# A change to a kernel

A Trainium2 kernel in raw Bass. Each change is traced through the code before it is run; then its result is given, and at the end why.

## The inputs

From the reference program:

~~~python
kernel_name = 'mk_seq_preln_d1_jaxref_r4_4c3b13'
_drawn_inputs = setup_inputs
def setup_inputs(seed: int=0):
    np.random.seed(seed)
    _w = jnp.asarray
    def _L0_attn_setup():
        import jax, jax.numpy as jnp
        import numpy as np
        B, L, D = (8, 1024, 256)
        EPS = 1e-05
        key = jax.random.key(seed)
        ks = jax.random.split(key, 8)
        s = 0.02
        return {'x': jax.random.normal(ks[0], (B, L, D), dtype=jnp.float32), 'decay': jnp.full((D,), 0.9, dtype=jnp.float32), 'Wr': jax.random.normal(ks[1], (D, D), dtype=jnp.float32) * s, 'br': jnp.zeros((D,), dtype=jnp.float32), 'Wg': jax.random.normal(ks[2], (D, D), dtype=jnp.float32) * s, 'bg': jnp.zeros((D,), dtype=jnp.float32), 'Wo': jax.random.normal(ks[3], (D, D), dtype=jnp.float32) * s, 'bo': jnp.zeros((D,), dtype=jnp.float32), 'ln_w': jnp.ones((D,), dtype=jnp.float32), 'ln_b': jnp.zeros((D,), dtype=jnp.float32)}
    _L0_attn_in = _L0_attn_setup()
    def _L0_ffn_setup():
        import jax, jax.numpy as jnp
        import numpy as np
        NUM_HEADS = 16
        TOP_K = 2
        key = jax.random.key(seed)
        ks = jax.random.split(key, 5)
        B, S, D, E = (4, 512, 256, 8)
        scale = 0.02
        return {'x': jax.random.normal(ks[0], (B, S, D), dtype=jnp.float32), 'W_qkv': jax.random.normal(ks[1], (D, 3 * D), dtype=jnp.float32) * scale, 'b_qkv': jnp.zeros((3 * D,), dtype=jnp.float32), 'W_gate': jax.random.normal(ks[2], (D, E), dtype=jnp.float32) * scale, 'b_gate': jnp.zeros((E,), dtype=jnp.float32), 'W_experts': jax.random.normal(ks[3], (E, D, D), dtype=jnp.float32) * scale, 'b_experts': jnp.zeros((E, D), dtype=jnp.float32)}
    _L0_ffn_in = _L0_ffn_setup()
    _d = {'L0_attn_x': _L0_attn_in['x'], 'L0_attn_decay': _L0_attn_in['decay'], 'L0_attn_Wr': _L0_attn_in['Wr'], 'L0_attn_br': _L0_attn_in['br'], 'L0_attn_Wg': _L0_attn_in['Wg'], 'L0_attn_bg': _L0_attn_in['bg'], 'L0_attn_Wo': _L0_attn_in['Wo'], 'L0_attn_bo': _L0_attn_in['bo'], 'L0_attn_ln_w': _L0_attn_in['ln_w'], 'L0_attn_ln_b': _L0_attn_in['ln_b'], 'L0_ffn_W_qkv': _L0_ffn_in['W_qkv'], 'L0_ffn_b_qkv': _L0_ffn_in['b_qkv'], 'L0_ffn_W_gate': _L0_ffn_in['W_gate'], 'L0_ffn_b_gate': _L0_ffn_in['b_gate'], 'L0_ffn_W_experts': _L0_ffn_in['W_experts'], 'L0_ffn_b_experts': _L0_ffn_in['b_experts']}
    _x0 = _d['L0_attn_x']
    _d['L0_attn_x'] = jax.random.normal(jax.random.fold_in(jax.random.key(seed), 1), (4, 2048, 256), dtype=_x0.dtype)
    del _x0
    return _d
def setup_inputs(seed=0):
    import zlib
    import numpy as np
    out = dict(_drawn_inputs(seed))
    spreads = {'L0_attn_decay': (0.8999999761581421, 0.2),
     'L0_attn_br': (0.0, 0.1),
     'L0_attn_bg': (0.0, 0.447),
     'L0_attn_bo': (0.0, 0.1),
     'L0_attn_ln_w': (1.0, 0.2),
     'L0_attn_ln_b': (0.0, 0.1),
     'L0_ffn_b_qkv': (0.0, 0.1),
     'L0_ffn_b_gate': (0.0, 0.1),
     'L0_ffn_b_experts': (0.0, 0.349)}
    factors = {}
    for name, (base, spread) in spreads.items():
        noise = np.random.default_rng([zlib.crc32(name.encode()), seed]).standard_normal(out[name].shape)
        drawn = base * np.exp(spread * noise) if base else spread * noise
        out[name] = jnp.asarray(drawn.astype(out[name].dtype))
    for name, factor in factors.items():
        out[name] = (out[name] * factor).astype(out[name].dtype)
    return out
~~~

## The kernel

This version passes the check below. Parts that the changes do not touch are left out, as marked.

~~~python
from contextlib import ExitStack, nullcontext
import concourse.bass as bass
from concourse import mybir
F32 = mybir.dt.float32
BF16 = mybir.dt.bfloat16
I32 = mybir.dt.int32
ALU = mybir.AluOpType
ACT = mybir.ActivationFunctionType
AX = mybir.AxisListType
P = 128
B, L, D = 4, 2048, 256
DH = D // P
T = B * L
TILES = T // P
EPS = 1e-5
SPAN = 512
SPANS = T // SPAN
STEPS = 32
CHUNKS = L // STEPS
LANES = B * CHUNKS
GL = LANES // 2
GB = B // 2
SWEEPS = 4
TOLERANCE = 2.0 ** -21
HEADS, HD = 16, 16
E, TOP_K = 8, 2
V_DECAY, V_BR, V_BG, V_LNW, V_LNB, V_BQ, V_BK = range(0, 14, 2)
NVEC = 14
class Steps:
    def __init__(self, sem, start=0):
        self.sem, self.start, self.n = sem, start, 0
    def add(self, ins):
        ins.then_inc(self.sem, 1)
        self.n += 1
        return self.start + self.n
    def wait(self, eng):
        eng.wait_ge(self.sem, self.start + self.n)
def statistics(nc, vec, own, s, sums, spread, n):
    me, mo = sums[:, 0:n, 1], sums[:, 0:n, 4]
# ... lines 40 to 62 left out
def normalise_and_gate(nc, k):
    X, gain, drive, vec_in = k["xy"], k["gain"], k["drive"], k["vec"]
    with ExitStack() as ctx:
        sem = lambda name: ctx.enter_context(nc.semaphore(name))
        sb = lambda name, shape, dt=F32: ctx.enter_context(nc.sbuf_tensor(name, shape, dt))
        ps = lambda name, shape, dt=F32: ctx.enter_context(nc.psum_tensor(name, shape, dt))
        PARTS = 8
        PT = TILES // PARTS
# ... lines 71 to 81 left out
        block = ctx.enter_context(nc.Block())
        @block.sync
        def _(sp):
            xv = k["in_x"].rearrange("(t p) d -> p t d", p=P)
            for c in range(PARTS):
                sp.dma_start(X[:, c * PT:(c + 1) * PT, :], xv[:, c * PT:(c + 1) * PT, :]).then_inc(x_in[c], 16)
                if c == 0:
                    sp.dma_start(vec_in[:], k["in_vec"]).then_inc(const_in, 16)
                    sp.dma_start(k["ident"][:], k["in_ident"]).then_inc(const_in, 16)
                    sp.dma_start(wg[:], k["in_wg"].rearrange("(k p) e -> p k e", p=P)).then_inc(const_in, 16)
                    sp.dma_start(k["wr"][:], k["in_wr"].rearrange("(k p) e -> p k e", p=P)).then_inc(const_in, 16)
        @block.vector
        def _(vec):
            own = Steps(stats_own)
            for c in range(PARTS):
                vec.wait_ge(x_in[c], 16)
                for t in range(c * PT, (c + 1) * PT):
                    own.add(nc.vector.bn_stats(sums[:, t, :], X[:, t, :]))
            statistics(nc, vec, own, s, sums, lambda ins: ins.then_inc(var_ready, 1), TILES)
            vec.wait_ge(decay_ready, 1)
            own.add(nc.vector.tensor_scalar(k["away"][:], k["keep"][:], -1.0, 1.0, ALU.mult, ALU.add))
# ... lines 103 to 130 left out
        def _(act):
            act.wait_ge(const_in, 64)
            nc.scalar.activation(k["keep"][:], vec_in[:, V_DECAY:V_DECAY + DH], ACT.Sigmoid).then_inc(decay_ready, 1)
            act.wait_ge(var_ready, 1)
            nc.scalar.activation(s["root"][:], s["var"][:], ACT.Sqrt).then_inc(root_ready, 1)
            with act.Fori(0, SPANS // 2) as i:
                for u in range(2):
                    g = i * 2 + u
                    act.wait_ge(xnT_psum, g + 3)
                    nc.scalar.copy(drive[:, 0, bass.ds(g * SPAN, SPAN)], xnT_ps[:, u, 0, :]).then_inc(xnT_act, 1)
                    for m in range(DH):
                        act.wait_ge(z_psum, 2 * g + m + 1)
                        nc.scalar.activation(gain[:, m, bass.ds(g * SPAN, SPAN)], z_ps[:, u, m, :], ACT.Sigmoid,
                                             bias=vec_in[:, V_BG + m:V_BG + m + 1]).then_inc(z_ready, 1)
        @block.tensor
        def _(pe):
            pe.wait_ge(const_in, 64)
            pe.sem_inc(xnT_psum, 2)
            with pe.Fori(0, SPANS // 2) as i:
                for u in range(2):
                    g = i * 2 + u
                    pe.wait_ge(xn_ready, g + 1)
                    for m in range(DH):
                        for j in range(4):
                            ins = nc.tensor.transpose(xnT_ps[:, u, m, j * P:(j + 1) * P],
                                                      xn[:, j, m * P:(m + 1) * P], k["ident"][:])
                    ins.then_inc(xnT_psum, 1)
                    pe.wait_ge(xnT_ready, g + 1)
                    pe.wait_ge(xnT_act, g + 1)
                    for m in range(DH):
                        for q in range(DH):
                            ins = nc.tensor.matmul(z_ps[:, u, m, :], wg[:, q, m * P:(m + 1) * P],
                                                   drive[:, q, bass.ds(g * SPAN, SPAN)], start=(q == 0), stop=(q == DH - 1))
                        ins.then_inc(z_psum, 1)
def lanes_of(ap, g):
    return ap[:, g, :, :].rearrange("p m (b c) -> p m b c", c=CHUNKS)
def always(eng):
    return nullcontext()
def unless_agreed(k):
    return lambda eng: eng.If(eng.value_load(k["agree"][:], min_val=0, max_val=P) != P)
def sweep(nc, k, name, count, when=always):
    state, start = k["state"], k["start"]
    hist = k["xy"][:].rearrange("p t d -> p (t d)").rearrange("p (m c s) -> p m c s", m=DH, s=STEPS)
    drive = k["drive"][:].rearrange("p m (c s) -> p m c s", s=STEPS)
    gain = k["gain"][:].rearrange("p m (c s) -> p m c s", s=STEPS)
    with ExitStack() as ctx:
        sem = lambda n: ctx.enter_context(nc.semaphore(f"{name}_{n}"))
        sb = lambda n, shape, dt=F32: ctx.enter_context(nc.sbuf_tensor(f"{name}_{n}", shape, dt))
        ps = lambda n, shape, dt=F32: ctx.enter_context(nc.psum_tensor(f"{name}_{n}", shape, dt))
        free = sb("free", [P, 2, DH, GL])
        bent = sb("bent", [P, 2, DH, GL])
        pred = ps("pred", [P, 2, 512])
        own = sem("own")
        state_ready = [sem(f"state_ready{g}") for g in range(2)]
        pred_ready = [sem(f"pred_ready{g}") for g in range(2)]
        stored = [sem(f"stored{g}") for g in range(2)]
        block = ctx.enter_context(nc.Block())
        TURN = 8
# ... lines 189 to 222 left out
        def _(pe):
            with when(pe), pe.Fori(0, count) as n:
                with pe.Fori(0, STEPS) as t:
                    for g in range(2):
                        pe.wait_ge(state_ready[g], n * (STEPS + 1) + t + 1)
                        for m in range(DH):
                            for q in range(DH):
                                ins = nc.tensor.matmul(pred[:, g, m * GL:(m + 1) * GL], k["wr"][:, q, m * P:(m + 1) * P],
                                                       state[:, g, q, :], start=(q == 0), stop=(q == DH - 1))
                        ins.then_inc(pred_ready[g], 1)
        @block.scalar
        def _(act):
            for g in range(2):
                act.sem_inc(stored[g], 1)
            with when(act), act.Fori(0, count) as n:
                with act.Fori(0, STEPS) as t:
                    for g in range(2):
                        at = slice(g * GL, (g + 1) * GL)
                        act.wait_ge(state_ready[g], n * (STEPS + 1) + t + 2)
                        nc.scalar.copy(hist[:, :, at, bass.ds(t, 1)].rearrange("p m c o -> p m (c o)"),
                                       state[:, g, :, :]).then_inc(stored[g], 1)
def clear_states(nc, k):
    with nc.Block() as block:
        @block.vector
        def _(vec):
            nc.vector.memset(k["state"][:], 0.0)
            nc.vector.memset(k["start"][:], 0.0)
            nc.vector.memset(k["ones"][:], 1.0)
def look_at_defect(nc, k):
    with ExitStack() as ctx:
        sem = lambda n: ctx.enter_context(nc.semaphore(f"defect_{n}"))
        sb = lambda n, shape, dt=F32: ctx.enter_context(nc.sbuf_tensor(f"defect_{n}", shape, dt))
        size, gap, wide = sb("size", [P, 2, DH, GL]), sb("gap", [P, 2, DH, GL]), sb("wide", [P, 2, DH, GL])
        most, bound, close, all_close = sb("most", [P, DH]), sb("bound", [P, DH]), sb("close", [P, 2, DH, GL]), sb("all_close", [P, 1])
        total = ctx.enter_context(nc.psum_tensor("defect_total", [P, 1], F32))
        own, flags_ready, total_ready = sem("own"), sem("flags_ready"), sem("total_ready")
        block = ctx.enter_context(nc.Block())
        @block.vector
        def _(vec):
            mine = Steps(own)
            flat = lambda ap: ap[:].rearrange("p g m c -> p (g m c)")
            mine.add(nc.vector.scalar_tensor_tensor(out=flat(size), in0=flat(k["state"]), scalar=-1.0, in1=flat(k["state"]),
                                                    op0=ALU.mult, op1=ALU.max))
            mine.add(nc.vector.memset(gap[:], 0.0))
            mine.wait(vec)
            for g in range(2):
                for m in range(DH):
                    mine.add(nc.vector.tensor_tensor(lanes_of(gap, g)[:, m, :, 1:CHUNKS],
                                                     lanes_of(k["state"], g)[:, m, :, 0:CHUNKS - 1],
                                                     lanes_of(k["start"], g)[:, m, :, 1:CHUNKS], ALU.subtract))
            mine.add(nc.vector.tensor_reduce(most[:], size[:].rearrange("p g m c -> p m g c"), AX.XY, ALU.max))
            mine.wait(vec)
            mine.add(nc.vector.tensor_scalar(bound[:], most[:], TOLERANCE, None, ALU.mult))
            mine.add(nc.vector.scalar_tensor_tensor(out=flat(wide), in0=flat(gap), scalar=-1.0, in1=flat(gap),
                                                    op0=ALU.mult, op1=ALU.max))
            mine.wait(vec)
            for m in range(DH):
                mine.add(nc.vector.tensor_scalar(close[:, :, m, :], wide[:, :, m, :], bound[:, m:m + 1], None, ALU.is_le))
            mine.wait(vec)
            nc.vector.tensor_reduce(all_close[:], close[:], AX.XYZ, ALU.min).then_inc(flags_ready, 1)
            vec.wait_ge(total_ready, 1)
            nc.vector.tensor_copy(k["agree"][:], total[0:1, :])
        @block.tensor
        def _(pe):
            pe.wait_ge(flags_ready, 1)
            nc.tensor.matmul(total[:], k["ones"][:], all_close[:], start=True, stop=True).then_inc(total_ready, 1)
def over_spans(eng, body):
    for u in range(2):
        body(u, u, u == 0, False)
# ... lines 292 to 296 left out
def project_states(nc, k):
    hist = k["xy"][:].rearrange("p t d -> p (t d)").rearrange("p (m t) -> p m t", m=DH)
    vec_in = k["vec"]
    with ExitStack() as ctx:
        sem = lambda n: ctx.enter_context(nc.semaphore(f"proj_{n}"))
        sb = lambda n, shape, dt=F32: ctx.enter_context(nc.sbuf_tensor(f"proj_{n}", shape, dt))
        ps = lambda n, shape, dt=F32: ctx.enter_context(nc.psum_tensor(f"proj_{n}", shape, dt))
# ... lines 304 to 315 left out
        const_in, own = sem("const_in"), sem("own")
# ... lines 317 to 321 left out
        block = ctx.enter_context(nc.Block())
# ... lines 323 to 325 left out
        def _(sp):
            sp.dma_start(wo[:], k["in_wo"].rearrange("(k p) e -> p k e", p=P)).then_inc(const_in, 16)
            sp.dma_start(bo[:], k["in_bo"]).then_inc(const_in, 16)
            for u in range(2):
                sp.dma_start(x1[:, u, :, :], xv[:, u, :, :]).then_inc(x_in[u], 16)
            with sp.Fori(0, SPANS // 2 - 1) as i:
                for u in range(2):
                    sp.wait_ge(x1_ready, i * 2 + u + 1)
                    sp.dma_start(x1v[:, bass.ds(i * 2 + u, 1), :, :].rearrange("p g j d -> p (g j) d"),
                                 x1[:, u, :, :]).then_inc(x1_out[u], 16)
                    sp.wait_ge(x1_out[u], i * 16 + 16)
                    sp.dma_start(x1[:, u, :, :],
                                 xv[:, bass.ds(i * 2 + 2 + u, 1), :, :].rearrange("p g j d -> p (g j) d")).then_inc(x_in[u], 16)
            for u in range(2):
                sp.wait_ge(x1_ready, SPANS - 1 + u)
                sp.dma_start(x1v[:, SPANS - 2 + u, :, :], x1[:, u, :, :]).then_inc(x1_out[u], 16)
            for u in range(2):
                sp.wait_ge(x1_out[u], 16 * SPANS // 2)
        @block.gpsimd
        def _(pool):
            pool.wait_ge(const_in, 32)
            with pool.Fori(0, SPANS // 2) as i:
                for u in range(2):
                    pool.wait_ge(x_in[u], i * 16 + 16)
                    nc.gpsimd.tensor_tensor(x1[:, u, :, :], x1[:, u, :, :], bo[:].unsqueeze(1).to_broadcast([P, 4, D]),
                                            ALU.add).then_inc(xb_ready, 1)
        @block.scalar
        def _(act):
            nc.scalar.copy(hs[:, 0, :, :], hist[:, :, 0:SPAN]).then_inc(hs_ready, 1)
            def body(g, u, is_first, is_last):
                if not is_last:
                    if not is_first:
                        act.wait_ge(h_psum, g)
                    nc.scalar.copy(hs[:, 1 - u, :, :], hist[:, :, bass.ds((g + 1) * SPAN, SPAN)]).then_inc(hs_ready, 1)
                act.wait_ge(var_ready, g + 1)
                nc.scalar.activation(s["root"][:], s["var"][:], ACT.Sqrt).then_inc(root_ready, 1)
                act.wait_ge(hT_psum, g + 1)
                if not is_first:
                    act.wait_ge(o_psum, g)
                for m in range(DH):
                    ins = nc.scalar.activation(hT[:, m, :], hT_ps[:, m, :], ACT.Identity,
                                               bias=vec_in[:, V_LNB + m:V_LNB + m + 1],
                                               scale=vec_in[:, V_LNW + m:V_LNW + m + 1])
                ins.then_inc(hT_ready, 1)
            over_spans(act, body)
            act.wait_ge(var_ready, SPANS + 1)
            nc.scalar.activation(s1["root"][:], s1["var"][:], ACT.Sqrt).then_inc(root_ready, 1)
        @block.tensor
        def _(pe):
            pe.wait_ge(const_in, 32)
            def turn_to_tokens(g, u):
                pe.wait_ge(hs_ready, g + 1)
                for j in range(4):
                    for m in range(DH):
                        ins = nc.tensor.transpose(h_ps[:, u, j, m * P:(m + 1) * P], hs[:, u, m, j * P:(j + 1) * P], k["ident"][:])
                ins.then_inc(h_psum, 1)
            turn_to_tokens(0, 0)
            def body(g, u, is_first, is_last):
                if not is_last:
                    turn_to_tokens(g + 1, 1 - u)
                pe.wait_ge(hn_ready, g + 1)
                for m in range(DH):
                    for j in range(4):
                        ins = nc.tensor.transpose(hT_ps[:, m, j * P:(j + 1) * P], hn[:, j, m * P:(m + 1) * P], k["ident"][:])
                ins.then_inc(hT_psum, 1)
                pe.wait_ge(hT_ready, g + 1)
                if not is_first:
                    pe.wait_ge(x1_ready, g)
                for j in range(4):
                    for q in range(DH):
                        ins = nc.tensor.matmul(o_ps[:, j, :], hT[:, q, j * P:(j + 1) * P], wo[:, q, :],
                                               start=(q == 0), stop=(q == DH - 1))
                ins.then_inc(o_psum, 1)
            over_spans(pe, body)
        @block.vector
        def _(vec):
            def take_products(mine, g, u):
                vec.wait_ge(o_psum, g + 1)
                vec.wait_ge(xb_ready, g + 1)
                mine.add(nc.vector.tensor_tensor(x1[:, u, :, :], o_ps[:], x1[:, u, :, :], ALU.add))
                mine.wait(vec)
                for j in range(4):
                    ins = nc.vector.bn_stats(sums1[:, bass.ds(g * 4 + j, 1), :].rearrange("p o c -> p (o c)"), x1[:, u, j, :])
                ins.then_inc(x1_ready, 1)
            def body(g, u, is_first, is_last):
                mine = Steps(own, 0 if is_first else g * 16 - 1)
                vec.wait_ge(h_psum, g + 1)
                for j in range(4):
                    mine.add(nc.vector.bn_stats(sums[:, j, :], h_ps[:, u, j, :]))
                statistics(nc, vec, mine, s, sums, lambda ins: ins.then_inc(var_ready, 1), 4)
                if not is_first:
                    take_products(mine, g - 1, 1 - u)
                vec.wait_ge(root_ready, g + 1)
                inverse_root(nc, vec, mine, s, 4)
                mine.wait(vec)
                if not is_first:
                    vec.wait_ge(hT_psum, g)
                for j in range(4):
                    ins = nc.vector.tensor_scalar(hn[:, j, :], h_ps[:, u, j, :], s["mean"][:, j:j + 1], s["rstd"][:, j:j + 1],
                                                  ALU.subtract, ALU.mult)
                ins.then_inc(hn_ready, 1)
            over_spans(vec, body)
            mine = Steps(own, SPANS * 16 - 1)
            take_products(mine, SPANS - 1, 1)
            vec.wait_ge(x1_ready, SPANS)
            statistics(nc, vec, mine, s1, sums1, lambda ins: ins.then_inc(var_ready, 1), TILES)
            vec.wait_ge(root_ready, SPANS + 1)
            inverse_root(nc, vec, mine, s1, TILES)
def run_block(nc, sems, build_block):
    with nc.Block() as block:
        build_block(block)
    for s in sems:
        nc.gpsimd.sem_clear(s)
    nc.all_engine_barrier()
def project_batch(nc, k, b):
    acc, parts, values, vec_in = k["acc"], k["parts"], k["values"], k["vec"]
    NT = L // P
    with ExitStack() as ctx:
        names = []
        def sem(n):
            names.append(ctx.enter_context(nc.semaphore(f"tok_{n}")))
            return names[-1]
        sb = lambda n, shape, dt=F32: ctx.enter_context(nc.sbuf_tensor(f"tok_{n}", shape, dt))
        ps = lambda n, shape, dt=F32: ctx.enter_context(nc.psum_tensor(f"tok_{n}", shape, dt))
        xn = sb("xn", [P, 4, D])
        xs = sb("xs", [P, DH, SPAN])
        whole = sb("whole", [P, 2, SPAN])
        rest = sb("rest", [P, 2, SPAN])
        top, lg, ex, tot, inv, pr = (sb("top", [P, 4]), sb("lg", [P, 4, E]), sb("ex", [P, 4, E]), sb("tot", [P, 4]),
                                     sb("inv", [P, 4]), sb("pr", [P, 4, E]))
        more, same, same_before, ahead = (sb(n, [P, 4, E, E]) for n in ("more", "same", "same_before", "ahead"))
        rank = sb("rank", [P, 4, E])
        share = sb("share", [P, 4, 32])
        shareT = sb("shareT", [P, 4, 32])
        xT_ps = ps("xT_ps", [P, DH, SPAN])
        qk_ps, v_ps = ps("qk_ps", [P, 2, SPAN]), ps("v_ps", [P, 2, D])
        e_ps, l_ps = ps("e_ps", [P, 2, 2 * D]), ps("l_ps", [P, 4, E])
        bias_ps = xT_ps[:].rearrange("p m t -> p (m t)").rearrange("p (j d) -> p j d", j=4)
        x_first, x_rest, own = sem("x_first"), sem("x_rest"), sem("own")
        xn_ready, xT_psum, xs_low, xs_high, l_psum, lg_ready, ex_ready, share_ready, bias_psum, bias_taken = (
            sem(n) for n in ("xn_ready", "xT_psum", "xs_low", "xs_high", "l_psum", "lg_ready", "ex_ready",
                             "share_ready", "bias_psum", "bias_taken"))
        v_psum, v_taken, qk_psum, qk_taken, rest_taken, e_psum, e_taken = (
            sem(n) for n in ("v_psum", "v_taken", "qk_psum", "qk_taken", "rest_taken", "e_psum", "e_taken"))
        G = L // SPAN
        def spans(eng, body):
            body(0, True)
            with eng.Fori(1, G) as g:
                body(g, False)
        def blocks(block):
            x1v = k["x1"].rearrange("(b j p) d -> p b j d", p=P, j=NT)
            @block.sync
            def _(sp):
                for sem_, lo, hi in ((x_first, 0, 4), (x_rest, 4, NT)):
                    sp.dma_start(acc[:, lo:hi, :], x1v[:, bass.ds(b, 1), lo:hi, :].rearrange("p b j d -> p (b j) d")).then_inc(sem_, 16)
            @block.scalar
            def _(act):
                def body(g, is_first):
                    act.wait_ge(xT_psum, g + 1)
                    if not is_first:
                        act.wait_ge(e_psum, g * 16)
                    nc.scalar.copy(xs[:, 0, :], xT_ps[:, 0, :]).then_inc(xs_low, 1)
                    act.wait_ge(lg_ready, g + 1)
                    nc.scalar.activation(ex[:], lg[:], ACT.Exp).then_inc(ex_ready, 1)
                    for o in range(4):
                        v = V_BQ + o if o < 2 else V_BK + o - 2
                        act.wait_ge(qk_psum, g * 4 + o + 1)
                        if o >= 2 or not is_first:
                            act.wait_ge(rest_taken, g * 4 + o - 1)
                        nc.scalar.activation(parts[:, 3 * (o // 2), o % 2, bass.ds(g * SPAN, SPAN)], qk_ps[:, o % 2, :],
                                             ACT.Identity, bias=vec_in[:, v:v + 1])
                        nc.scalar.activation(whole[:, o % 2, :], qk_ps[:, o % 2, :], ACT.Identity,
                                             bias=vec_in[:, v:v + 1]).then_inc(qk_taken, 1)
                spans(act, body)
            @block.tensor
            def _(pe):
                def body(g, is_first):
# ... lines 503 to 517 left out
                        ins = nc.tensor.matmul(l_ps[:, j, :], k["row"][0:1, 0:P], k["row"][0:1, P:P + E], start=False, stop=True)
# ... lines 519 to 537 left out
                    for n in range(16):
# ... lines 539 to 541 left out
                        for q in range(DH):
                            ins = nc.tensor.matmul(e_ps[:, n % 2, :], xs[:, q, j * P:(j + 1) * P],
                                                   k["wexp"][:, q, e2 * 2 * D:(e2 + 1) * 2 * D], start=(q == 0), stop=(q == DH - 1))
                        ins.then_inc(e_psum, 1)
                    for j in range(4):
                        for r in range(4):
                            at = slice(32 * r, 32 * r + 32)
                            ins = nc.tensor.matmul(bias_ps[at, j, :], shareT[at, j, :], k["bexp"][at, :], start=True, stop=True)
                    ins.then_inc(bias_psum, 1)
                spans(pe, body)
            @block.vector
            def _(vec):
                OWN = 34
                def body(g, is_first):
                    mine = Steps(own, g * OWN + 1)
                    t0 = b * NT + g * 4
                    for j in range(4):
                        ins = nc.vector.tensor_scalar(xn[:, j, :], acc[:, bass.ds(g * 4 + j, 1), :].rearrange("p o d -> p (o d)"),
                                                      k["mean1"][:, bass.ds(t0 + j, 1)], k["rstd1"][:, bass.ds(t0 + j, 1)],
                                                      ALU.subtract, ALU.mult)
                    ins.then_inc(xn_ready, 1)
                    vec.wait_ge(xT_psum, g + 1)
                    nc.vector.tensor_copy(xs[:, 1, :], xT_ps[:, 1, :]).then_inc(xs_high, 1)
                    vec.wait_ge(l_psum, g + 1)
                    mine.add(nc.vector.tensor_reduce(top[:], l_ps[:], AX.X, ALU.max))
                    mine.wait(vec)
                    nc.vector.tensor_tensor(lg[:], l_ps[:], top[:].unsqueeze(2).to_broadcast([P, 4, E]),
# ... lines 569 to 586 left out
                    mine.wait(vec)
                    mine.add(nc.vector.tensor_tensor(same_before[:], same[:], k["lower"][:].unsqueeze(1).to_broadcast([P, 4, E, E]), ALU.mult))
                    mine.wait(vec)
                    mine.add(nc.vector.tensor_tensor(ahead[:], more[:], same_before[:], ALU.add))
                    mine.wait(vec)
                    mine.add(nc.vector.tensor_reduce(rank[:], ahead[:], AX.X, ALU.add))
                    mine.wait(vec)
                    mine.add(nc.vector.scalar_tensor_tensor(out=share[:, :, 0:E], in0=rank[:], scalar=TOP_K - 0.5, in1=pr[:],
                                                            op0=ALU.is_lt, op1=ALU.mult))
                    mine.wait(vec)
                    nc.vector.transpose(shareT[:].rearrange("p j c -> p (j c)"), share[:].rearrange("p j c -> p (j c)")).then_inc(share_ready, 1)
                    for o in range(4):
                        first = 3 * (o // 2)
                        at = bass.ds(g * SPAN, SPAN)
                        vec.wait_ge(qk_taken, g * 4 + o + 1)
                        nc.vector.tensor_tensor(rest[:, o % 2, :], whole[:, o % 2, :], parts[:, first, o % 2, at],
                                                ALU.subtract).then_inc(rest_taken, 1)
                        vec.wait_ge(rest_taken, g * 4 + o + 1)
                        mine.add(nc.vector.tensor_copy(parts[:, first + 1, o % 2, at], rest[:, o % 2, :]))
                        mine.wait(vec)
                        mine.add(nc.vector.tensor_tensor(parts[:, first + 2, o % 2, at], rest[:, o % 2, :],
                                                         parts[:, first + 1, o % 2, at], ALU.subtract))
                    for n in range(16):
# ... lines 610 to 612 left out
                        for e in range(2):
                            ins = nc.vector.scalar_tensor_tensor(
                                out=mine_at, in0=e_ps[:, n % 2, e * D:(e + 1) * D],
                                scalar=share[:, j, 2 * e2 + e:2 * e2 + e + 1], in1=mine_at, op0=ALU.mult, op1=ALU.add)
                            if e == 0:
                                mine.add(ins)
# ... lines 619 to 624 left out
                    vec.wait_ge(bias_taken, g + 1)
                    assert mine.n == OWN, mine.n
                nc.vector.memset(share[:], 0.0).then_inc(own, 1)
                vec.wait_ge(own, 1)
                vec.wait_ge(x_first, 16)
                body(0, True)
                vec.wait_ge(x_rest, 16)
                with vec.Fori(1, G) as g:
                    body(g, False)
        run_block(nc, names, blocks)
Q_PARTS = (0, 0, 1, 0, 2, 1)
K_PARTS = (3, 4, 3, 5, 3, 4)
ROWS = 6 * 16
GH = 4
def load_stacks(nc, k, eng, s, m, arrived):
    for which, plan in (("qst", Q_PARTS), ("kst", K_PARTS)):
        for i, part in enumerate(plan):
            for h in range(GH):
                at = 64 * s + HD * h
                eng.dma_start(k[which][HD * i:HD * i + HD, s, h, :],
                              k["parts"][at:at + HD, part, bass.ds(m, 1), :].rearrange("p o t -> p (o t)")).then_inc(arrived, 16)
    return 2 * 6 * GH * 16
def load_first(nc, k):
    with ExitStack() as ctx:
        arrived = ctx.enter_context(nc.semaphore("first_arrived"))
        def blocks(block):
            @block.sync
            def _(sp):
                sp.wait_ge(arrived, load_stacks(nc, k, sp, 0, 0, arrived))
        run_block(nc, [arrived], blocks)
def find_maxima(nc, k, s, when):
    qst, kst = k["qst"], k["kst"]
    QT = L // P
    with ExitStack() as ctx:
        names = []
        def sem(n):
            names.append(ctx.enter_context(nc.semaphore(f"max{s}_{n}")))
            return names[-1]
        sb = lambda n, shape, dt=F32: ctx.enter_context(nc.sbuf_tensor(f"max{s}_{n}", shape, dt))
        ps = lambda n, shape, dt=F32: ctx.enter_context(nc.psum_tensor(f"max{s}_{n}", shape, dt))
        big, neg = sb("big", [P, GH * QT]), sb("neg", [P, GH * QT])
        rows, left = sb("rows", [GH * QT, P]), sb("left", [GH * QT, P])
        three = sb("three", [GH * QT, 3, P], BF16)
        s_ps = ps("s_ps", [P, 4, SPAN])
        n_ps = ps("n_ps", [P, P])
        s_psum, s_taken, neg_ready, n_psum, own, three_ready, moved = (
            sem(n) for n in ("s_psum", "s_taken", "neg_ready", "n_psum", "own", "three_ready", "moved"))
        def blocks(block):
            @block.tensor
            def _(pe):
                pe.sem_inc(s_taken, 1)
                with when(pe):
                    with pe.Fori(0, GH * QT) as n:
                        pe.wait_ge(s_taken, n + 1)
                        q_tile = qst[0:ROWS, s, :, :].rearrange("r h t -> r (h t)")[:, bass.ds(n * P, P)]
                        for c in range(4):
                            h_off = (n // QT) * L + c * SPAN
                            ins = nc.tensor.matmul(s_ps[:, c, :], q_tile,
                                                   kst[0:ROWS, s, :, :].rearrange("r h t -> r (h t)")[:, bass.ds(h_off, SPAN)],
                                                   start=True, stop=True)
                        ins.then_inc(s_psum, 1)
                    pe.wait_ge(neg_ready, 1)
                    nc.tensor.transpose(n_ps[0:GH * QT, :], neg[:], k["ident"][:]).then_inc(n_psum, 1)
            @block.vector
            def _(vec):
                with when(vec):
                    with vec.Fori(0, GH * QT) as n:
                        vec.wait_ge(s_psum, n + 1)
                        nc.vector.tensor_reduce(big[:, bass.ds(n, 1)], s_ps[:], AX.XY, ALU.max).then_inc(s_taken, 1)
                    vec.wait_ge(s_taken, GH * QT + 1)
                    nc.vector.tensor_scalar(neg[:], big[:], -1.0, None, ALU.mult).then_inc(neg_ready, 1)
                    mine = Steps(own)
                    vec.wait_ge(n_psum, 1)
                    mine.add(nc.vector.tensor_copy(rows[:], n_ps[0:GH * QT, :]))
                    mine.wait(vec)
                    mine.add(nc.vector.tensor_copy(three[:, 0, :], rows[:]))
                    mine.wait(vec)
                    mine.add(nc.vector.tensor_tensor(left[:], rows[:], three[:, 0, :], ALU.subtract))
                    mine.wait(vec)
                    mine.add(nc.vector.tensor_copy(three[:, 1, :], left[:]))
                    mine.wait(vec)
                    nc.vector.tensor_tensor(three[:, 2, :], left[:], three[:, 1, :], ALU.subtract).then_inc(three_ready, 1)
            @block.sync
            def _(sp):
                with when(sp):
                    sp.wait_ge(three_ready, 1)
                    for i in range(3):
                        sp.dma_start(qst[ROWS + i:ROWS + i + 1, s, :, :].rearrange("o h (t c) -> o (h t) c", c=P),
                                     three[:, i, :]).then_inc(moved, 16)
                    sp.wait_ge(moved, 48)
        run_block(nc, names, blocks)
def attend(nc, k, s, hp):
    qst, kst, acc = k["qst"], k["kst"], k["acc"]
    KT, UNITS = L // P, 2 * (L // P)
    VC = HD + 1
    with ExitStack() as ctx:
        names = []
        def sem(n):
            names.append(ctx.enter_context(nc.semaphore(f"att{s}_{n}")))
            return names[-1]
        sb = lambda n, shape, dt=F32: ctx.enter_context(nc.sbuf_tensor(f"att{s}_{n}", shape, dt))
        ps = lambda n, shape, dt=F32: ctx.enter_context(nc.psum_tensor(f"att{s}_{n}", shape, dt))
# ... lines 727 to 731 left out
        pv_ps, oT_ps = ps("pv_ps", [P, SPAN]), ps("oT_ps", [P, 4, P])
        s_psum, exp_done, pv_done, mixed_ready, oT_psum, own, vg_ready, arrived, added = (
            sem(n) for n in ("s_psum", "exp_done", "pv_done", "mixed_ready", "oT_psum", "own", "vg_ready", "arrived", "added"))
        def query_spans(eng, body):
            body(0, True)
            with eng.Fori(1, L // SPAN) as it:
                body(it, False)
        def blocks(block):
            @block.sync
            def _(sp):
                sp.wait_ge(arrived, load_stacks(nc, k, sp, 1 - s, hp if s == 0 else 1 - hp, arrived))
            @block.gpsimd
            def _(pool):
                nc.gpsimd.tensor_copy(vg[:], k["values"][:, :, bass.ds(hp * 8 + s * 4, 4), :]).then_inc(vg_ready, 1)
            @block.tensor
            def _(pe):
                def scores(it, u):
                    kt, pair = u // 2, u % 2
                    for h in range(2):
                        ins = nc.tensor.matmul(s_ps[:, u % 3, h, :], kst[0:ROWS + 3, s, 2 * pair + h, kt * P:(kt + 1) * P],
                                               qst[0:ROWS + 3, s, 2 * pair + h, bass.ds(it * SPAN, SPAN)], start=True, stop=True)
                    ins.then_inc(s_psum, 1)
                def turn_back(it):
                    pe.wait_ge(mixed_ready, it)
                    for c in range(4):
                        ins = nc.tensor.transpose(oT_ps[:, c, :], mixed[:, c * P:(c + 1) * P], k["ident"][:])
                    ins.then_inc(oT_psum, 1)
                def body(it, is_first):
# ... lines 760 to 763 left out
                    for kt in range(KT):
# ... lines 765 to 768 left out
                        if kt == 0:
                            if is_first:
                                pe.wait_ge(vg_ready, 1)
                            else:
                                pe.wait_ge(mixed_ready, it)
# ... lines 774 to 785 left out
            def _(act):
                def body(it, is_first):
                    for u in range(UNITS):
                        act.wait_ge(s_psum, it * UNITS + u + 1)
                        if u >= 4 or not is_first:
                            act.wait_ge(pv_done, it * KT + u // 2 - 1)
                        nc.scalar.activation(probs[:, u % 4, :, :], s_ps[:, u % 3, :, :], ACT.Exp,
                                             scale=HD ** -0.5).then_inc(exp_done, 1)
                query_spans(act, body)
            @block.vector
            def _(vec):
                with vec.Fori(0, L // SPAN) as it:
                    mine = Steps(own, it * 2)
                    vec.wait_ge(pv_done, it * KT + KT)
                    nc.vector.tensor_copy(mixed[:], pv_ps[:]).then_inc(mixed_ready, 1)
                    vec.wait_ge(oT_psum, it + 1)
                    heads = oT_ps[:].rearrange("p c (h e) -> p (c h) e", e=32)
                    mine.add(nc.vector.reciprocal(inv[:], heads[:, :, HD]))
                    mine.wait(vec)
                    mine.add(nc.vector.tensor_tensor(out[:], heads[:, :, 0:HD], inv[:].unsqueeze(2).to_broadcast([P, 4 * GH, HD]), ALU.mult))
                    mine.wait(vec)
                    at = acc[:, bass.ds(it * 4, 4), bass.ds(hp * P + s * 64, GH * HD)]
                    nc.vector.tensor_tensor(at, at, out[:].rearrange("p (c h) d -> p c (h d)", c=4), ALU.add).then_inc(added, 1)
        run_block(nc, names, blocks)
def store_batch(nc, k, b):
    with ExitStack() as ctx:
        stored = ctx.enter_context(nc.semaphore("batch_stored"))
        def blocks(block):
            @block.sync
            def _(sp):
                sp.dma_start(k["out"].rearrange("(b j p) d -> p b j d", p=P, j=L // P)[:, bass.ds(b, 1), :, :]
                             .rearrange("p b j d -> p (b j) d"), k["acc"][:]).then_inc(stored, 16)
                sp.wait_ge(stored, 16)
        run_block(nc, [stored], blocks)
def load_ffn_constants(nc, k):
    with ExitStack() as ctx:
        arrived = ctx.enter_context(nc.semaphore("ffn_arrived"))
        block = ctx.enter_context(nc.Block())
        @block.sync
        def _(sp):
            halves = lambda a: a.rearrange("(k p) e -> p k e", p=P)
            for dst, src in (("wqkv", halves(k["in_wqkv"])), ("wexp", halves(k["in_wexp"])), ("wgate", halves(k["in_wgate"])),
                             ("bv", k["in_bv"]), ("bexp", k["in_bexp"]), ("row", k["in_row"]), ("lower", k["in_lower"])):
                sp.dma_start(k[dst][:], src).then_inc(arrived, 16)
            sp.wait_ge(arrived, 7 * 16)
        @block.vector
        def _(vec):
            nc.vector.memset(k["zero"][:], 0.0)
            nc.vector.memset(k["values"][:], 1.0)
            nc.vector.memset(k["kst"][ROWS:ROWS + 3, :, :, :], 1.0)
def feed_forward(nc, k):
    with ExitStack() as ctx:
        sb = lambda n, shape, dt=F32: ctx.enter_context(nc.sbuf_tensor(n, shape, dt))
        k["acc"] = sb("acc", [P, L // P, D])
        k["parts"] = sb("parts", [P, 6, DH, L], BF16)
        k["values"] = sb("values", [P, L // P, HEADS, HD + 1])
        k["qst"] = sb("qst", [P, 2, GH, L], BF16)
        k["kst"] = sb("kst", [P, 2, GH, L], BF16)
        k["wqkv"], k["wexp"], k["wgate"] = sb("wqkv", [P, DH, 3 * D]), sb("wexp", [P, DH, E * D]), sb("wgate", [P, DH, E])
        k["bv"], k["bexp"], k["row"], k["lower"] = sb("bv", [P, D]), sb("bexp", [P, D]), sb("row", [1, P + E]), sb("lower", [P, E, E])
        k["zero"] = sb("zero", [P, P], BF16)
        load_ffn_constants(nc, k)
        with nc.Fori(0, B) as b:
            project_batch(nc, k, b)
            load_first(nc, k)
            with nc.Fori(0, 2) as hp:
                for s in range(2):
                    find_maxima(nc, k, s, always)
                    attend(nc, k, s, hp)
            store_batch(nc, k, b)
def build(nc, io):
    with ExitStack() as ctx:
        sb = lambda name, shape, dt=F32: ctx.enter_context(nc.sbuf_tensor(name, shape, dt))
        k = dict(io)
        k["vec"] = sb("vec", [P, NVEC])
        k["ident"] = sb("ident", [P, P])
        k["wr"] = sb("wr", [P, DH, D])
        k["keep"] = sb("keep", [P, DH])
        k["away"] = sb("away", [P, DH])
        k["mean1"], k["rstd1"] = sb("mean1", [P, TILES]), sb("rstd1", [P, TILES])
        with ExitStack() as scan:
            sb2 = lambda name, shape, dt=F32: scan.enter_context(nc.sbuf_tensor(name, shape, dt))
            k["xy"] = sb2("xy", [P, TILES, D])
            inner = scan.enter_context(ExitStack())
            sb2 = lambda name, shape, dt=F32: inner.enter_context(nc.sbuf_tensor(name, shape, dt))
            k["gain"] = sb2("gain", [P, DH, T])
            k["drive"] = sb2("drive", [P, DH, T])
            normalise_and_gate(nc, k)
            k["state"] = sb2("state", [P, 2, DH, GL])
            k["start"] = sb2("start", [P, 2, DH, GL])
            k["ones"] = sb2("ones", [P, P])
            k["agree"] = sb2("agree", [1, 1], I32)
            clear_states(nc, k)
            sweep(nc, k, "sweep", SWEEPS)
            look_at_defect(nc, k)
            sweep(nc, k, "rest", CHUNKS, unless_agreed(k))
            inner.close()
            project_states(nc, k)
        feed_forward(nc, k)
def kernel(L0_attn_x, L0_attn_decay, L0_attn_Wr, L0_attn_br, L0_attn_Wg, L0_attn_bg, L0_attn_Wo, L0_attn_bo,
           L0_attn_ln_w, L0_attn_ln_b, L0_ffn_W_qkv, L0_ffn_b_qkv, L0_ffn_W_gate, L0_ffn_b_gate,
           L0_ffn_W_experts, L0_ffn_b_experts):
    import numpy as np
    import concourse.bacc as bacc
    from concourse.bass_utils import run_bass_kernel_spmd
    lay = np.ascontiguousarray
    halves = lambda v: np.asarray(v).reshape(DH, P).T
    bqkv = np.asarray(L0_ffn_b_qkv)
    spread = np.zeros((P, D), np.float32)
    for r in range(0, P, 32):
        spread[r:r + E] = np.asarray(L0_ffn_b_experts)
    arrays = {
        "in_x": lay(np.asarray(L0_attn_x).reshape(T, D)),
        "in_vec": lay(np.concatenate([halves(v) for v in (L0_attn_decay, L0_attn_br, L0_attn_bg, L0_attn_ln_w,
                                                          L0_attn_ln_b, bqkv[0:D], bqkv[D:2 * D])], axis=1)),
        "in_ident": np.eye(P, dtype=np.float32),
        "in_wg": lay(np.asarray(L0_attn_Wg).T),
        "in_wr": lay(np.asarray(L0_attn_Wr).T),
        "in_wo": lay(np.asarray(L0_attn_Wo).T),
        "in_wqkv": lay(np.asarray(L0_ffn_W_qkv)),
        "in_wexp": lay(np.asarray(L0_ffn_W_experts).transpose(1, 0, 2).reshape(D, E * D)),
        "in_wgate": lay(np.asarray(L0_ffn_W_gate)),
        "in_bv": lay(np.broadcast_to(bqkv[2 * D:], (P, D))),
        "in_bexp": spread,
        "in_row": lay(np.concatenate([np.ones(P, np.float32), np.asarray(L0_ffn_b_gate)])[None]),
        "in_lower": lay(np.broadcast_to(np.tri(E, k=-1, dtype=np.float32), (P, E, E))),
        "in_bo": lay(np.broadcast_to(np.asarray(L0_attn_bo), (P, D))),
    }
    nc = bacc.Bacc("TRN2", target_bir_lowering=False, num_devices=1)
    io = {n: nc.dram_tensor(n, a.shape, mybir.dt.from_np(a.dtype), kind="ExternalInput").ap() for n, a in arrays.items()}
    io["out"] = nc.dram_tensor("out", (T, D), F32, kind="ExternalOutput").ap()
    io["x1"] = nc.dram_tensor("x1", (T, D), F32).ap()
    build(nc, io)
    r = run_bass_kernel_spmd(nc, [arrays], core_ids=[0])
    return r.results[0]["out"].reshape(B, L, D)
~~~

## The check

Each version is built for the chip and then run in the instruction-level simulator with its race detector on. The run must end, and the outputs must be finite and agree with the reference within bounds. A version can fail by a data race, a semaphore race, a deadlock, NaN or inf, wrong values, a read of memory that it has not written, or a refusal by the build. The simulator fills memory that was never written with NaN and refuses most reads of bytes that still belong to an earlier tile. The race detector takes semaphore waits and drains, with what follows from them, as order. Queue order serves between TensorE's matmuls and transposes, except in the row-tile case below; on another engine it does not order a compute instruction's write after an earlier compute instruction's read, whatever the distance. It also counts as data races, when nothing orders them, two engines on one PSUM bank and 32-partition quadrant, reads included; two matmuls from different row tiles of one tiling mode into one bank and quadrant; and two Pool instructions in which different Q7 cores both read or both write the same 16 partitions, the cores being counted from each operand's start partition. A wait on an engine's compute instruction covers its earlier compute instructions. Most reads of SBUF or PSUM bytes last written under another tensor's name are refused, padding included.

## Change 1, to the kernel above

~~~diff
--- before.py
+++ after.py
@@ -166,8 +166,8 @@
     return ap[:, g, :, :].rearrange("p m (b c) -> p m b c", c=CHUNKS)
 def always(eng):
     return nullcontext()
-def unless_agreed(k):
-    return lambda eng: eng.If(eng.value_load(k["agree"][:], min_val=0, max_val=P) != P)
+def unless(flag):
+    return lambda eng: eng.If(eng.value_load(flag[:], min_val=0, max_val=P) != P)
 def sweep(nc, k, name, count, when=always):
     state, start = k["state"], k["start"]
     hist = k["xy"][:].rearrange("p t d -> p (t d)").rearrange("p (m c s) -> p m c s", m=DH, s=STEPS)
@@ -455,13 +455,18 @@
                                      sb("inv", [P, 4]), sb("pr", [P, 4, E]))
         more, same, same_before, ahead = (sb(n, [P, 4, E, E]) for n in ("more", "same", "same_before", "ahead"))
         rank = sb("rank", [P, 4, E])
+        highest, lowest = sb("highest", [P, 4 * (L // SPAN)]), sb("lowest", [P, 4 * (L // SPAN)])
+        widest, wide, both, by_head = (sb("widest", [P, 4 * (L // SPAN)]), sb("wide", [P, 4]), sb("both", [P, DH]), sb("by_head", [P, HEADS]))
+        bound, safe, all_safe = sb("bound", [P, HEADS]), sb("safe", [P, HEADS]), sb("all_safe", [P, 1])
         share = sb("share", [P, 4, 32])
         shareT = sb("shareT", [P, 4, 32])
         xT_ps = ps("xT_ps", [P, DH, SPAN])
         qk_ps, v_ps = ps("qk_ps", [P, 2, SPAN]), ps("v_ps", [P, 2, D])
         e_ps, l_ps = ps("e_ps", [P, 2, 2 * D]), ps("l_ps", [P, 4, E])
         bias_ps = xT_ps[:].rearrange("p m t -> p (m t)").rearrange("p (j d) -> p j d", j=4)
+        head_ps, safe_ps = l_ps[:].rearrange("p j e -> p (j e)")[:, 0:HEADS], l_ps[0:1, 2, 0:1]
         x_first, x_rest, own = sem("x_first"), sem("x_rest"), sem("own")
+        by_head_ready, bound_psum, safe_ready, safe_psum = (sem(n) for n in ("by_head_ready", "bound_psum", "safe_ready", "safe_psum"))
         xn_ready, xT_psum, xs_low, xs_high, l_psum, lg_ready, ex_ready, share_ready, bias_psum, bias_taken = (
             sem(n) for n in ("xn_ready", "xT_psum", "xs_low", "xs_high", "l_psum", "lg_ready", "ex_ready",
                              "share_ready", "bias_psum", "bias_taken"))
@@ -549,6 +554,10 @@
                             ins = nc.tensor.matmul(bias_ps[at, j, :], shareT[at, j, :], k["bexp"][at, :], start=True, stop=True)
                     ins.then_inc(bias_psum, 1)
                 spans(pe, body)
+                pe.wait_ge(by_head_ready, 1)
+                nc.tensor.matmul(head_ps, k["all_ones"][:], by_head[:], start=True, stop=True).then_inc(bound_psum, 1)
+                pe.wait_ge(safe_ready, 1)
+                nc.tensor.matmul(safe_ps, k["all_ones"][:, 0:1], all_safe[:], start=True, stop=True).then_inc(safe_psum, 1)
             @block.vector
             def _(vec):
                 OWN = 34
@@ -599,6 +608,8 @@
                         first = 3 * (o // 2)
                         at = bass.ds(g * SPAN, SPAN)
                         vec.wait_ge(qk_taken, g * 4 + o + 1)
+                        nc.vector.tensor_reduce(highest[:, bass.ds(g * 4 + o, 1)], whole[:, o % 2, :], AX.X, ALU.max)
+                        nc.vector.tensor_reduce(lowest[:, bass.ds(g * 4 + o, 1)], whole[:, o % 2, :], AX.X, ALU.min)
                         nc.vector.tensor_tensor(rest[:, o % 2, :], whole[:, o % 2, :], parts[:, first, o % 2, at],
                                                 ALU.subtract).then_inc(rest_taken, 1)
                         vec.wait_ge(rest_taken, g * 4 + o + 1)
@@ -631,7 +642,27 @@
                 vec.wait_ge(x_rest, 16)
                 with vec.Fori(1, G) as g:
                     body(g, False)
+                mine = Steps(own, G * OWN + 1)
+                mine.wait(vec)
+                mine.add(nc.vector.scalar_tensor_tensor(out=widest[:], in0=lowest[:], scalar=-1.0, in1=highest[:],
+                                                        op0=ALU.mult, op1=ALU.max))
+                mine.wait(vec)
+                mine.add(nc.vector.tensor_reduce(wide[:], widest[:].rearrange("p (g o) -> p o g", o=4), AX.X, ALU.max))
+                mine.wait(vec)
+                mine.add(nc.vector.tensor_tensor(both[:], wide[:, 0:2], wide[:, 2:4], ALU.mult))
+                mine.wait(vec)
+                for m in range(DH):
+                    ins = nc.vector.tensor_scalar(by_head[:, 8 * m:8 * m + 8], k["member"][:], both[:, m:m + 1], None, ALU.mult)
+                ins.then_inc(by_head_ready, 1)
+                vec.wait_ge(bound_psum, 1)
+                mine.add(nc.vector.tensor_scalar(k["shift"][:], head_ps, -1.0, None, ALU.mult))
+                mine.add(nc.vector.tensor_scalar(safe[:], head_ps, SAFE, None, ALU.is_le))
+                mine.wait(vec)
+                nc.vector.tensor_reduce(all_safe[:], safe[:], AX.X, ALU.min).then_inc(safe_ready, 1)
+                vec.wait_ge(safe_psum, 1)
+                nc.vector.tensor_copy(k["ranged"][:], safe_ps)
         run_block(nc, names, blocks)
+SAFE = 160.0
 Q_PARTS = (0, 0, 1, 0, 2, 1)
 K_PARTS = (3, 4, 3, 5, 3, 4)
 ROWS = 6 * 16
@@ -651,7 +682,15 @@
             @block.sync
             def _(sp):
                 sp.wait_ge(arrived, load_stacks(nc, k, sp, 0, 0, arrived))
+            @block.gpsimd
+            def _(pool):
+                shift_by_bound(nc, k, pool, 0, 0)
         run_block(nc, [arrived], blocks)
+def shift_by_bound(nc, k, pool, s, m):
+    for h in range(GH):
+        ins = nc.gpsimd.tensor_scalar(k["qst"][ROWS:ROWS + 1, s, h, :], k["kst"][ROWS:ROWS + 1, s, h, :],
+                                      k["shift"][ROWS:ROWS + 1, bass.ds(m * 8 + s * GH + h, 1)], None, ALU.mult)
+    return ins
 def find_maxima(nc, k, s, when):
     qst, kst = k["qst"], k["kst"]
     QT = L // P
@@ -743,6 +782,7 @@
             @block.gpsimd
             def _(pool):
                 nc.gpsimd.tensor_copy(vg[:], k["values"][:, :, bass.ds(hp * 8 + s * 4, 4), :]).then_inc(vg_ready, 1)
+                shift_by_bound(nc, k, pool, 1 - s, hp if s == 0 else 1 - hp)
             @block.tensor
             def _(pe):
                 def scores(it, u):
@@ -825,12 +865,15 @@
         def _(sp):
             halves = lambda a: a.rearrange("(k p) e -> p k e", p=P)
             for dst, src in (("wqkv", halves(k["in_wqkv"])), ("wexp", halves(k["in_wexp"])), ("wgate", halves(k["in_wgate"])),
-                             ("bv", k["in_bv"]), ("bexp", k["in_bexp"]), ("row", k["in_row"]), ("lower", k["in_lower"])):
+                             ("bv", k["in_bv"]), ("bexp", k["in_bexp"]), ("row", k["in_row"]), ("lower", k["in_lower"]),
+                             ("member", k["in_member"])):
                 sp.dma_start(k[dst][:], src).then_inc(arrived, 16)
-            sp.wait_ge(arrived, 7 * 16)
+            sp.wait_ge(arrived, 8 * 16)
         @block.vector
         def _(vec):
             nc.vector.memset(k["zero"][:], 0.0)
+            nc.vector.memset(k["all_ones"][:], 1.0)
+            nc.vector.memset(k["qst"][ROWS:ROWS + 3, :, :, :], 0.0)
             nc.vector.memset(k["values"][:], 1.0)
             nc.vector.memset(k["kst"][ROWS:ROWS + 3, :, :, :], 1.0)
 def feed_forward(nc, k):
@@ -844,13 +887,15 @@
         k["wqkv"], k["wexp"], k["wgate"] = sb("wqkv", [P, DH, 3 * D]), sb("wexp", [P, DH, E * D]), sb("wgate", [P, DH, E])
         k["bv"], k["bexp"], k["row"], k["lower"] = sb("bv", [P, D]), sb("bexp", [P, D]), sb("row", [1, P + E]), sb("lower", [P, E, E])
         k["zero"] = sb("zero", [P, P], BF16)
+        k["all_ones"], k["member"], k["shift"] = sb("all_ones", [P, P]), sb("member", [P, 8]), sb("shift", [P, HEADS])
+        k["ranged"] = sb("ranged", [1, 1], I32)
         load_ffn_constants(nc, k)
         with nc.Fori(0, B) as b:
             project_batch(nc, k, b)
             load_first(nc, k)
             with nc.Fori(0, 2) as hp:
                 for s in range(2):
-                    find_maxima(nc, k, s, always)
+                    find_maxima(nc, k, s, unless(k["ranged"]))
                     attend(nc, k, s, hp)
             store_batch(nc, k, b)
 def build(nc, io):
@@ -878,7 +923,7 @@
             clear_states(nc, k)
             sweep(nc, k, "sweep", SWEEPS)
             look_at_defect(nc, k)
-            sweep(nc, k, "rest", CHUNKS, unless_agreed(k))
+            sweep(nc, k, "rest", CHUNKS, unless(k["agree"]))
             inner.close()
             project_states(nc, k)
         feed_forward(nc, k)
@@ -908,6 +953,7 @@
         "in_bv": lay(np.broadcast_to(bqkv[2 * D:], (P, D))),
         "in_bexp": spread,
         "in_row": lay(np.concatenate([np.ones(P, np.float32), np.asarray(L0_ffn_b_gate)])[None]),
+        "in_member": lay(np.repeat(np.eye(8, dtype=np.float32), HD, axis=0)),
         "in_lower": lay(np.broadcast_to(np.tri(E, k=-1, dtype=np.float32), (P, E, E))),
         "in_bo": lay(np.broadcast_to(np.asarray(L0_attn_bo), (P, D))),
     }
~~~

### Trace

1. The hunks, in order.
- `unless(flag)` replaces `unless_agreed`; same `value_load` against `P`.
- New SBUF tiles `highest`, `lowest`, `widest` [P,16], `wide`, `both`, `by_head`, `bound`, `safe`, `all_safe`; views `head_ps`, `safe_ps` of `l_ps`; four new semaphores.
- TensorE tail: two matmuls into the `l_ps` bank.
- VectorE body: two `tensor_reduce` of `whole`.
- VectorE tail on `own`: bound, `shift`, `ranged`. `SAFE = 160.0`.
- `load_first` and `attend`: Pool `shift_by_bound` writes `qst` row 96, reads `kst` row 96 and `shift`.
- Constants: `member` DMA, wait `8 * 16`, memsets of `all_ones` and `qst` rows 96 to 98.
- New tensors `all_ones`, `member`, `shift`, `ranged`; `find_maxima` becomes conditional; `in_member` [128,8].

2. Parts of `project_batch`, `attend`, `sweep` and the statistics helpers are left out; nothing below rests on them.

3. Can ScalarE overwrite `whole` under the new reduces? They follow `vec.wait_ge(qk_taken, g * 4 + o + 1)`, so the write is complete. The next write of that slot, at o+2, waits `rest_taken >= g*4 + (o+2) - 1 = g*4+o+1`. That increment sits on the subtraction issued after both reduces, and a wait on a compute instruction covers the engine's earlier compute instructions. For g=0, o=2 the value 1 covers the o=0 reduces. For g=1, o=0 the value 3 covers g=0, o=2. For g=3, o=3 the value 14 covers o=1. Columns run 0 to 15 in tiles 16 wide. The reduces add nothing to `own`, so `mine.n == OWN` stands.

4. Does the tail count on `own` agree? The memset gives 1 and each of four bodies gives 34, so 137 = `G * OWN + 1`. The first `mine.wait` asks 137. The last reduces are also covered by `vec.wait_ge(rest_taken, 16)` on VectorE itself. Waits follow at 138 (`widest`), 139 (`wide`), 140 (`both`), 142 (`shift`, `safe`). Each read of a fresh tile comes after its wait. `by_head_ready` sits on the second write, which covers the first.

5. Does `head_ps` collide with earlier use of `l_ps`? `head_ps` is columns 0 to 15 and `safe_ps` is column 16, partition 0, in one bank. VectorE's body reads of `l_ps` precede the `by_head` write, and TensorE waits `by_head_ready`. The second matmul waits `safe_ready`, on a reduce after both reads of `head_ps`. The final copy waits `safe_psum`. Both matmuls contract over 128 partitions from partition 0, so no second row tile enters. `start=True` clears only bits; the Trainium skill, "PSUM — Partial Sum Buffer", states that data in the zero region stays. ScalarE's printed lines do not touch `l_ps`. The next batch begins after `nc.all_engine_barrier()`, and the new semaphores are in `names`, so they are cleared.

6. Is the arithmetic a true bound? With o=0,1 the q halves and o=2,3 the k halves, `both[p,m]` is max|q| times max|k| for channel 128m+p. `member[p,j]` is 1 when p//16 = j. The all-ones matmul gives, on every partition, column 8m+j as the sum over head 8m+j's channels. That bounds |q·k|. The stacks take partitions `64*s + HD*h` of half m, which is head 8m+4s+h, matching `m * 8 + s * GH + h`. `ranged` is a sum of 128 flags, equal to P when all heads are safe.

7. Which branch runs? q and k have spread about sqrt(256)·0.02 = 0.32, plus a bias of spread 0.1. The maximum over 2048 tokens is about 1.2 to 1.3, the product about 1.6, and the sum over 16 channels about 25. That is far under 160, so `find_maxima` is skipped. The exponent is (s − 25)/4, about −6, well within range. bf16 rounding of the shift is common to every key and cancels in the normalisation.

8. Who writes `qst` rows 96 to 98 before the scores read `0:ROWS + 3`? The new memset zeroes all three under the name `qst`. Row 96 then receives 1.0 times `shift`. Rows 97 and 98 stay zero on these inputs. `load_first` fills s=0, m=0. `attend(s=0,hp)` fills s=1, m=hp. `attend(s=1,hp)` fills s=0, m=1−hp: half 1 for hp=0, and a spare half 0 for hp=1. These arguments equal those of `load_stacks`. The `shift` index peaks at 8+4+3 = 15.

9. Do the Pool writes meet another engine? In `attend` TensorE reads `qst[..., s, ...]` while Pool writes `1 - s`. The DMAs write partitions 0 to 95 and Pool writes partition 96. `kst` row 96 is only read. The consumer lies in a later block, behind the barrier of `run_block`. All operands are SBUF starting at partition 96, legal for Pool; the scalar is fp32.

10. Do neighbouring Pool instructions conflict across Q7 cores? The four `tensor_scalar` instructions all start at partition 96 with one partition. Counted from the operand's start, core 0 serves partition 96 in each, so they agree with one another. In `load_first` they are the only Pool compute instructions.

11. In `attend` they directly follow `nc.gpsimd.tensor_copy(vg[:], k["values"][:, :, ...]).then_inc(vg_ready, 1)`. `values` spans 128 partitions from 0, so partitions 96 to 111 are read by core 6. The next instruction reads `kst[96:97]` and `shift[96:97]`, counted as core 0, inside the same 16 partitions. If `vg` spans the partitions of its source, core 6 also writes 96 to 111 while core 0 writes `qst[96:97]`; the read pair suffices without that.

12. Is there an order between the two? The printed Pool block holds these two statements only. `vg_ready` is awaited by TensorE (`pe.wait_ge(vg_ready, 1)`), not by Pool, and `shift_by_bound` contains no wait or drain. The Trainium skill, "GPSIMD Engine Reference", warns that consecutive Pool instructions are no barrier between cores. The check counts two Pool instructions whose different cores both read the same 16 partitions as a data race. As worded, the rule turns on partitions, not on shared bytes, so this pair meets it at b=0, hp=0, s=0.

13. Space: the feed-forward tensors grow by 512+32+64 bytes plus a scalar, and the `project_batch` tiles by about 420 bytes. The printed tiles total about 196 KiB against about 208 KiB usable, so the growth fits. `attend`'s tiles are not all printed.

14. The remaining hunks: eight DMAs give 128 = `8 * 16`. The memsets write distinct tensors. `ranged` is copied fp32 to int32 with an exact value, 128, and is read only in later blocks. A skipped `find_maxima` skips all waits on three engines alike, and its lone `sem_inc` is cleared by `run_block`.

15. Weighing: counts, first reads and values close. The one fault found is the unordered Pool pair in `attend`, present on every schedule from the first call. The doubt is whether the detector also needs overlapping bytes, in which case the version would pass. The forecast is a data race between the `vg` copy and the first `shift_by_bound` instruction.

Verdict before the run: it fails with a data race (chance of passing: 27 in 100).

### Result

The version failed with a data race.

~~~text
RaceCondition: Serialization hazard (Pool instruction with Q7 core 6 reading SBUF partitions 96-111 then Pool instruction with Q7 core 0 reading SBUF partitions 96-111): the earlier instruction is Pool instruction #34 and engine Pool is only synchronized with Pool instructions through #33 when the current instruction issues; two Q7 cores both reading, or both writing, the same 16 SBUF partitions at the same time can corrupt data and hang the Pool engine (seen on trn2 hardware). Make the Pool engine wait for the earlier instruction's completion before it issues the current one.
Earlier instruction:
I-3300 :  PL TensorCopy out=[dt.float32@att0_vg_set:[[1088, 128], [1, 1088]]] in=[dt.float32@values_set:R[Pool_tmp_3307][[4352, 128], [272, 16], [1, 68]]]  update:S[att0_vg_ready]++1
Current instruction:
I-3309 :  PL TensorScalarPtr out=[dt.bfloat16@qst_set+1581056:[[16384, 1], [1, 2048]]] in=[dt.bfloat16@kst_set+1581056:[[16384, 1], [1, 2048]], dt.float32@shift_set:R[Pool_tmp_3314][[16, 1], [1, 1]]] op0=AluOpType.mult reverse0=False op1=AluOpType.bypass reverse1=False apply_transpose=False is_tensor_scalar_addr=False is_scalar_tensor_tensor=False is_tensor_tensor_scan=False negate_second_output=False 
~~~

## Trying a fix

Steps 11 and 12 found this fault: instruction I-3300 is the `vg` copy (#34, core 6) and I-3309 the first `shift_by_bound` instruction (core 0), both reading partitions 96-111. Pool is synchronized only through #33, so it needs a wait on `vg_ready` between them. `load_first` has no such pair.

~~~diff
--- before.py
+++ after.py
@@ -783,4 +783,5 @@
             def _(pool):
                 nc.gpsimd.tensor_copy(vg[:], k["values"][:, :, bass.ds(hp * 8 + s * 4, 4), :]).then_inc(vg_ready, 1)
+                pool.wait_ge(vg_ready, 1)
                 shift_by_bound(nc, k, pool, 1 - s, hp if s == 0 else 1 - hp)
             @block.tensor
~~~

The copy raises `vg_ready` once on completion, so Pool's wait for 1 covers it before core 0 touches partition 96. `run_block` clears the semaphore before each reuse, and TensorE still sees the same count. The four shift instructions use the same core. No increment or storage is added, and Pool's wait depends on no other engine. What remains is a later fault that the first one hid, in the conditional `find_maxima` or the shifted exponent; the counts and values traced above make that unlikely. Chance of passing: 88 in 100.

The patched version passed the check.

The run confirms that the wait cures the fault in the simulator; the patched version was not run on a chip. Pool now waits for its own copy to complete before the first `shift_by_bound` instruction, which is a real order. The patch gives up the overlap of copy and shift on different cores, and keeps the whole change. The printed lines show no other such pair.

## Why change 1 failed

The deciding rule comes from the check and the message: two cores that both read, or both write, the same 16 partitions need an order between their Pool instructions, even where they share no bytes. Before the change the `vg` copy was alone in the Pool block of `attend`, so nothing followed it there.

On the chip, the message reports corruption and Pool hangs seen on trn2. The Trainium skill, "GPSIMD Engine Reference", confirms that consecutive Pool instructions are no barrier; this kernel was not run on a chip.

The trace in hindsight. Steps 11 and 12 decided it. Step 2 is false in saying that nothing below rests on the left-out parts, since steps 5 and 13 do in part. The result settles the doubt of step 15: the two instructions read different tensors, so overlapping bytes are not needed. It also settles the condition in step 11: `att0_vg` spans 128 partitions. Step 7 rested on an estimate of the bound, and steps 5 and 13 partly on left-out lines; the patched version passed with `SAFE`, those PSUM views and the tiles unchanged, but the run does not print which branch was taken or how much space was used.

To carry over. When a Pool instruction is added behind another, count for each operand, from its start partition, which Q7 core serves which 16 partitions. Where different cores both read, or both write, one group, look for an order before the later instruction issues, even if the tensors are different: a wait by Pool on the earlier instruction's semaphore, a wait on something that itself follows its completion, or a drain.
